# A change to a kernel

A Trainium2 kernel in raw Bass. Each change is traced through the code before it is run; then its result is given, and at the end why.

## The inputs

From the reference program:

~~~python
kernel_name = 'mk_adaln_attn_ffn_d1_seqx_r8_7fd052'
~~~

The reference program's inputs, by name, type and shape:

~~~text
x: float32 [8, 128, 256]
itok_B_0_6: int32 [8]
itok_Bx257_0_4111: int32 [8, 257]
itok_B_37_3939: int32 [8]
L0_cond_W: float32 [256, 256]
L0_cond_A: float32 [8, 16, 256]
L0_cond_Bm: float32 [8, 256, 16]
L0_cond_scalings: float32 [8]
L0_attn_W_in: float32 [8224, 256]
L0_attn_W_out: float32 [256, 2048]
L0_attn_gamma: float32 [2048]
L0_attn_beta: float32 [2048]
L0_attn_D: float32 [32, 64]
L0_cond2_Wq: float32 [256, 256]
L0_cond2_Wk: float32 [128, 256]
L0_cond2_Wv: float32 [128, 256]
L0_cond2_Wo: float32 [256, 256]
L0_cond2_q_norm_scale: float32 [32]
L0_cond2_k_norm_scale: float32 [32]
L0_cond2_k_blocks: float32 [4112, 4, 16, 32]
L0_cond2_v_blocks: float32 [4112, 4, 16, 32]
L0_ffn_w1: float32 [1024, 256]
L0_ffn_w2: float32 [256, 1024]
~~~

## The kernel

This version passes the check below. Parts that the changes do not touch are left out, as marked.

~~~python
from contextlib import ExitStack
import concourse.bass as bass
from concourse import mybir
F32 = mybir.dt.float32
F32R = mybir.dt.float32r
BF16 = mybir.dt.bfloat16
I32 = mybir.dt.int32
ALU = mybir.AluOpType
ACT = mybir.ActivationFunctionType
AX = mybir.AxisListType
P = 128
B, T, DM = 8, 128, 256
TOK = B * T
HALF = TOK // 2
KD = DM // P
H, HP = 32, 64
DI = H * HP
NG = 8
GH = H // NG
GW = GH * HP
FT = DI // P
RANK_ALL = 128
AH, AG, HD = 8, 4, 32
QK = (AH + AG) * HD
KV = 2 * AG * HD
NBLK, BLK = 257, 16
# ... lines 27 to 32 stand in the diff
MAGIC = 12582912.0
NEG = -1.0e30
SM_SCALE = 1.0 / 16.0
TWO_PI = 6.283185307179586
TURN = (6.28125, 0.0019350051879882812, 3.019916050561733e-07)
PI_SAFE = 3.1415925
SKIP = 4096.0
C_ID, C_EYE, C_JM, C_INV, C_P, C_AD, C_TAB, C_GRP, C_N = 0, 128, 1152, 1408, 1424, 1425, 1426, 1434, 1438
# ... lines 41 to 43 left out
    def next(self):
        self.k += 1
        return self.now()
# ... lines 47 to 53 left out
def build(nc, d, out):
    ctx = ExitStack()
    with ctx:
        def sb(name, shape, dt=F32, where=ctx):
            return where.enter_context(nc.sbuf_tensor(name, shape, dt))
# ... lines 59 to 67 left out
        inv_freq = con[:, C_INV:C_INV + 16]
# ... lines 69 to 72 left out
        y_all = sb("y_all", [P, B, DI])
        woutT = sb("woutT", [P, FT, DM])
        gam = sb("gam", [P, 2, FT])
        ones = sb("ones", [P, P])
# ... lines 77 to 79 left out
        pos = sb("pos", [P, 2, B])
# ... lines 81 to 84 left out
        offf = sb("offf", [P, 2, B])
        slotf = sb("slotf", [P, 2, B])
        taddr = sb("taddr", [P, 2, B], I32)
        blk = sb("blk", [P, 2, B], I32)
        blkf = sb("blkf", [P, 2, B])
        key = sb("key", [P, 2, B])
        keyi = sb("keyi", [P, 2, B], I32)
        win = sb("win", [P, 2, B])
# ... lines 93 to 98 stand in the diff
        s_wa, s_alog, s_dec, s_dec0, s_decd = sem("s_wa"), sem("s_alog"), sem("s_dec"), sem("s_dec0"), sem("s_decd")
        s_wbc_in, s_wxz_in = sem("s_wbc_in"), sem("s_wxz_in")
# ... lines 101 to 103 left out
        s_dec_in, s_scan = sem("s_dec_in"), sem("s_scan")
        s_cb, s_g, s_y, s_y_free, s_gate = sem("s_cb"), sem("s_g"), sem("s_y"), sem("s_y_free"), sem("s_gate")
        s_dve, s_xd = sem("s_dve"), sem("s_xd")
        s_taddr, s_blk, s_key, s_keyd, s_keyrow = sem("s_taddr"), sem("s_blk"), sem("s_key"), sem("s_keyd"), sem("s_keyrow")
        s_old, s_win, s_newd = sem("s_old"), sem("s_win"), [sem("s_newd0"), sem("s_newd1")]
        s_kv = [sem(f"s_kv{b}") for b in range(B)]
        s_xtok = [sem("s_xtok0"), sem("s_xtok1")]
        s_w1in, s_w2in, s_wqkv, s_wo_in, s_nrow = sem("s_w1in"), sem("s_w2in"), sem("s_wqkv"), sem("s_wo_in"), sem("s_nrow")
        s_ones, s_betaw, s_betac, s_gamma = sem("s_ones"), sem("s_betaw"), sem("s_betac"), sem("s_gamma")
        s_wss, s_wsum, s_wms, s_wsqrt, s_wq = sem("s_wss"), sem("s_wsum"), sem("s_wms"), sem("s_wsqrt"), sem("s_wq")
        s_qall = sem("s_qall")
        s_ang, s_sin = sem("s_ang"), sem("s_sin")
        s_var, s_std, s_rstd, s_yn = sem("s_var"), sem("s_std"), sem("s_rstd"), sem("s_yn")
        s_tr, s_tr_act, s_tr_dve = sem("s_tr"), sem("s_tr_act"), sem("s_tr_dve")
        s_wout, s_x1, s_x1t, s_x1e = sem("s_wout"), sem("s_x1"), sem("s_x1t"), sem("s_x1e")
        s_qkv, s_sq, s_v, s_msq, s_rms, s_qn, s_rot, s_qk = (sem("s_qkv"), sem("s_sq"), sem("s_v"), sem("s_msq"), sem("s_rms"),
                                                            sem("s_qn"), sem("s_rot"), sem("s_qk"))
# ... lines 121 to 126 left out
        bank = ctx.enter_context(nc.psum_tensor("bank", [P, 8, 512], F32))
        phase1 = ExitStack()
# ... lines 129 to 144 stand in the diff
        th = sb1("th", [P, 2, GW])
        sz = sb1("sz", [P, 2, GW])
        xd = sb1("xd", [P, 2, GW])
        ysum = sb1("ysum", [P, 2, GW])
        zero = sb1("zero", [P, KD])
        d_row = sb1("d_row", [P, DI])
        y_flat = y_all[:].rearrange("p b f -> p (b f)")
        xT = y_flat[:, 0:2048].rearrange("p (k n) -> p k n", k=KD)
        xam = y_flat[:, 2048:3072]
        wcT = y_flat[:, 3072:3584].rearrange("p (k n) -> p k n", k=KD)
        aT = y_flat[:, 3584:3840].rearrange("p (k n) -> p k n", k=KD)
        bT = y_flat[:, 3840:4096]
        wa = y_flat[:, 4096:4352].rearrange("p (k n) -> p k n", k=KD)
        ea = y_flat[0:H, 4352:5376].rearrange("p (b t) -> p b t", b=B)
        decT = y_flat[0:H, 5376:6400].rearrange("p (b t) -> p b t", b=B)
        adi = sb1("adi", [P, B], I32)
        adf = sb1("adf", [P, B])
        scal = sb1("scal", [P, 1])
        amask = sb1("amask", [P, B])
        wa_hi = sb1("wa_hi", [P, KD, P], F32R)
        wa_lo = sb1("wa_lo", [P, KD, P], F32R)
# ... lines 166 to 177 stand in the diff
        wqkv = sb("wqkv", [P, KD, 512])
        woT = sb("woT", [P, KD, DM])
        nrow = sb("nrow", [P, 2, HD])
        rbuf = sb("rbuf", [P, 4 * 2 * QK])
        ang = rbuf[:, 0:128].rearrange("p (b i) -> p b i", b=B)
        kk, ks, r1, r2, r3, rc = (rbuf[:, 128 + 256 * q:384 + 256 * q].rearrange("p (a b i) -> p a b i", a=2, b=B)
                                  for q in range(6))
        trig = sb("trig", [P, 2, B, 16])
        rot = sb("rot", [P, 2, B, 2, 2, 16])
        sq, qn, tsin, tcos = (rbuf[:, 2 * QK * q:2 * QK * (q + 1)].rearrange("p (s n) -> p s n", s=2) for q in range(4))
# ... lines 188 to 193 left out
        kv_old = sb("kv_old", [P, B, KV])
# ... lines 195 to 214 left out
        w2q = sb("w2q", [P, FFT, DM], BF16)
        wss = sb("wss", [P, 2])
        wms = sb("wms", [P, 2])
        wsq = sb("wsq", [P, 2])
# ... lines 219 to 223 left out
        xqT = y_flat[:, 2048:2304].bitcast(BF16).rearrange("p (s k n) -> p s k n", s=2, k=KD)
        gq = fbuf[:, 0:1024].bitcast(BF16).rearrange("p (s n) -> p s n", s=2)
        gqT = fbuf[:, 1024:2048].bitcast(BF16).rearrange("p (s n) -> p s n", s=2)
        o_out = y_flat[:, 2304:2816].rearrange("p (s n) -> p s n", s=2)
        ao_sb = y_flat[:, 2816:3328].rearrange("p (s n) -> p s n", s=2)
        hid = y_flat[:, 8192:10240].rearrange("p (s n) -> p s n", s=2)
        gr = y_flat[:, 10240:11264]
        qz = y_flat[:, 11264:13312].rearrange("p (s g n) -> p s g n", s=2, g=AG)
        w1 = kv_new[:].rearrange("p b n -> p (b n)")
        w2 = kv_old[:].rearrange("p b n -> p (b n)")
        wr = rbuf[:, 1024:3072]
        block = ctx.enter_context(nc.Block())
        def mixer_over(eng):
            eng.wait_ge(s_y, NG * B + 2)
            eng.wait_ge(s_gate, NG * B + 2)
            eng.wait_ge(s_xz_act, NG * B * 2)
            eng.wait_ge(s_wxz, NG)
        @block.sync
        def _(sp):
# ... lines 243 to 254 left out
            sp.dma_start(woutT[:], d["woutT"]).then_inc(s_mid, 16)
            sp.dma_start(gam[:], d["gam"]).then_inc(s_mid, 16)
# ... lines 257 to 259 left out
            sp.dma_start(dec_b[:], dec_d[0:GH].rearrange("h b t -> h (b t)").partition_broadcast(P)).then_inc(s_dec_in, 16)
            with sp.Fori(1, NG) as g:
                sp.wait_ge(s_wbc, g)
                sp.dma_start(wbc[:], d["wbc"][bass.ds(g, 1)].rearrange("o p k n -> (o p) k n")).then_inc(s_wbc_in, 16)
                sp.wait_ge(s_wxz, g)
                sp.dma_start(wxz[:], d["wxz"][bass.ds(g, 1)].rearrange("o p k n -> (o p) k n")).then_inc(s_wxz_in, 16)
                sp.wait_ge(s_scan, g * GH)
                sp.dma_start(dec_b[:], dec_d[bass.ds(g * GH, GH)].rearrange("h b t -> h (b t)").partition_broadcast(P)).then_inc(s_dec_in, 16)
# ... lines 268 to 277 stand in the diff
                sp.dma_start(key_d.rearrange("b t -> t b"), key[:, 1, :]).then_inc(s_keyd, 16)
            sp.wait_ge(s_keyd, 16)
            sp.dma_start(keyrow[:], key_d.rearrange("b t -> (b t)").partition_broadcast(P)).then_inc(s_keyrow, 16)
            sp.dma_start(woT[:], d["woT"]).then_inc(s_wo_in, 16)
            for n in range(B):
# ... lines 283 to 287 left out
                sp.dma_start(new_d[n * T:(n + 1) * T, :], kvrow[:, n % 2, :]).then_inc(s_newd[n % 2], 16)
# ... lines 289 to 294 left out
        def _(pool):
            nc.gpsimd.memset(zero[:], 0.0).then_inc(s_zero, 1)
            pool.wait_ge(s_zero, 1)
            with pool.Fori(0, NG) as g:
                pool.wait_ge(s_wbc_in, g * 16 + 16)
                pool.wait_ge(s_proj, g * 16 + 8)
                nc.gpsimd.tensor_tensor(wbc_hi[:], wbc[:], zero[:].unsqueeze(2).broadcast_to([P, KD, 512]), ALU.add).then_inc(s_hi, 1)
                pool.wait_ge(s_hi, g * 2 + 1)
                nc.gpsimd.tensor_tensor(wbc_lo[:], wbc[:], wbc_hi[:].bitcast(F32), ALU.subtract).then_inc(s_wbc, 1)
                pool.wait_ge(s_wxz_in, g * 16 + 16)
                pool.wait_ge(s_proj, g * 16 + 16)
# ... lines 306 to 329 stand in the diff
                    pool.wait_ge(s_qk, 2 * n - 2)
                for t, dst in enumerate((tsin, tcos)):
                    for a, (lo, heads) in enumerate(((0, AH), (AH * HD, AG))):
                        nc.gpsimd.tensor_tensor(
                            dst[:, s, lo:lo + heads * HD].rearrange("p (h e) -> p h e", e=HD),
                            qn[:, s, lo:lo + heads * HD].rearrange("p (h e) -> p h e", e=HD),
                            rot[:, t, n, a, :, :].rearrange("p u i -> p (u i)").unsqueeze(1).broadcast_to([P, heads, HD]),
                            ALU.mult).then_inc(s_rot, 1)
            pool.wait_ge(s_win, 1)
            pool.wait_ge(s_newd[0], 16 * B // 2)
# ... lines 340 to 345 stand in the diff
                                                 bounds_check=TOK - 1, oob_is_err=False).then_inc(s_kv[b], 16)
            for b in range(3):
                written(b)
            for n in range(B):
# ... lines 350 to 352 left out
                nc.gpsimd.tensor_tensor(qz[:, n % 2, :, :], kqT[:, n % 2, 2 * P:4 * P].unsqueeze(1).broadcast_to([P, AG, 2 * P]),
                                        group_rows.unsqueeze(2).broadcast_to([P, AG, 2 * P]), ALU.mult).then_inc(s_qz, 1)
# ... lines 355 to 357 left out
        def _(act):
            for u in range(4):
                m, half = u % 2, u // 2
                act.wait_ge(s_h0, u + 1)
                nc.scalar.copy(h0hi[:, m, half * HALF:(half + 1) * HALF], bank[:, 2 + u, :]).then_inc(s_h0hi, 1)
# ... lines 363 to 370 left out
            act.wait_ge(s_betaw, 1)
            nc.scalar.copy(betaw[:], bank[0:1, 4, 0:DM]).then_inc(s_betac, 1)
            with act.Fori(0, NG) as g:
# ... lines 374 to 377 left out
                for b in range(B):
                    act.wait_ge(s_y, g * B + b + 1)
                    act.wait_ge(s_xz_free, g * B + b + 7)
# ... lines 381 to 396 stand in the diff
                if n >= 2:
                    act.wait_ge(s_tr, 4 * n - 4)
                act.wait_ge(s_rstd, n + 1)
                nc.scalar.activation(nwt[:, n % 2, :], y_all[:, n, :], ACT.Identity, bias=nmr[:, n % 2:n % 2 + 1],
                                     scale=rstd[:, n % 2:n % 2 + 1]).then_inc(s_yn, 1)
            def squares(n):
# ... lines 403 to 406 left out
                    act.wait_ge(s_newd[s], 16 * (n // 2))
                nc.scalar.activation(sq[:, s, :], bank[:, 7, 0:QK], ACT.Square).then_inc(s_sq, 1)
# ... lines 409 to 418 stand in the diff
                        if n >= 2:
                            act.wait_ge(s_wout, n - 1)
                        nc.scalar.copy(tr[:, n % 2, q * 512:(q + 1) * 512], bank[:, q, :]).then_inc(s_tr_act, 1)
                if n >= 2:
# ... lines 423 to 431 stand in the diff
                act.wait_ge(s_nb, n + 1)
                if n >= 2:
                    act.wait_ge(s_o, 2 * n - 2)
                for h in range(AH):
                    sl = slice(h * NKEY, (h + 1) * NKEY)
                    nc.scalar.activation(nwt[:, s, sl], nwt[:, s, sl], ACT.Exp, bias=nb[:, s, h:h + 1], scale=SM_SCALE,
                                         accum_out=esum[:, s, h:h + 1]).then_inc(s_exp, 1)
# ... lines 439 to 443 left out
            act.wait_ge(s_yn, B)
# ... lines 445 to 447 left out
            for n in range(B + 3):
# ... lines 449 to 455 left out
                if 0 <= n - 1 < B:
# ... lines 457 to 459 left out
                    nc.scalar.copy(oT[:, 1 - s, :, :].rearrange("p k n -> p (k n)"), bank[:, 0, 0:DM]).then_inc(s_ote, 1)
# ... lines 461 to 482 left out
        def _(dve):
# ... lines 484 to 504 left out
            for u in range(4):
# ... lines 506 to 508 left out
                nc.vector.tensor_tensor(h0lo[:, m, sl], bank[:, 2 + u, :], h0hi[:, m, sl].bitcast(F32),
                                        ALU.subtract).then_inc(s_h0lo, 1)
# ... lines 511 to 515 left out
            nc.vector.tensor_scalar(pos[:, 0, :], kvf[:], pcol, -float(WIN), ALU.add, ALU.add).then_inc(s_dve, 1)
            step.next()
            nc.vector.tensor_scalar(pos[:, 1, :], kvf[:], pcol, None, ALU.add).then_inc(s_dve, 1)
            step.next()
            nc.vector.tensor_scalar(thr[:], kvf[:], -1.0, float(WIN), ALU.mult, ALU.add).then_inc(s_dve, 1)
# ... lines 521 to 523 left out
            nc.vector.tensor_scalar(posc[:], pos[:], 0.0, None, ALU.max).then_inc(s_dve, 1)
# ... lines 525 to 529 left out
            nc.vector.tensor_scalar(offi[:], posi[:], BLK - 1, None, ALU.bitwise_and).then_inc(s_dve, 1)
            dve.wait_ge(s_dve, step.next())
            nc.vector.tensor_copy(slotf[:], slot[:]).then_inc(s_dve, 1)
            step.next()
            nc.vector.tensor_copy(offf[:], offi[:]).then_inc(s_dve, 1)
# ... lines 535 to 541 stand in the diff
                    nc.vector.tensor_tensor_scan(decay[:, h, :], dec_b[:, h, :], eye, 0.0, ALU.mult, ALU.add).then_inc(s_scan, 1)
                def finish(b):
# ... lines 544 to 546 left out
                    nc.vector.tensor_tensor(ysum[:, s, :], bank[:, 6 + s, 0:GW], xd[:, s, :], ALU.add).then_inc(s_y_free, 1)
                    dve.wait_ge(s_xz_free, g * B + b + 9)
                    dve.wait_ge(s_y_free, g * B + b + 3)
                    nc.vector.scalar_tensor_tensor(
                        y_all[:, b, bass.ds(g * GW, GW)], ysum[:, s, :], 0.5, sz[:, s, :],
                        ALU.mult, ALU.mult).then_inc(s_gate, 1)
                for b in range(B):
                    s = b % 2
                    dve.wait_ge(s_y, g * B + b + 1)
                    if b == 0:
                        dve.wait_ge(s_scan, g * GH + GH)
                    dve.wait_ge(s_cb, g * B + b + 1)
                    nc.vector.tensor_tensor(
                        gT[:, s, :, :].rearrange("s (i e) t -> s e i t", e=2),
                        bank[:, 2 + 2 * s:4 + 2 * s, 0:256].rearrange("s e (i t) -> s e i t", t=T),
                        decay[:, :, b * T:(b + 1) * T].rearrange("s (i e) t -> s e i t", e=2),
                        ALU.mult).then_inc(s_g, 1)
                    dve.wait_ge(s_gate, g * B + b + 1)
                    dve.wait_ge(s_xz_act, g * 16 + b * 2 + 2)
                    nc.vector.tensor_tensor(xd[:, s, :], bank[:, b % 2, 0:GW], d_row[:, bass.ds(g * GW, GW)],
                                            ALU.mult).then_inc(s_xd, 1)
                    nc.vector.scalar_tensor_tensor(sz[:, s, :], th[:, s, :], 1.0, bank[:, b % 2, GW:2 * GW],
# ... lines 569 to 640 stand in the diff
                    dve.wait_ge(s_rms, n - 1)
                dve.wait_ge(s_sq, n + 1)
                nc.vector.tensor_reduce(ss[:, s, :], sq[:, s, :].rearrange("p (h e) -> p h e", e=HD), AX.X,
                                        ALU.add).then_inc(s_dve, 1)
                dve.wait_ge(s_dve, step.next())
                nc.vector.tensor_scalar(msq[:, s, :], ss[:, s, :], 1.0 / HD, RMS_EPS, ALU.mult, ALU.add).then_inc(s_msq, 1)
                dve.wait_ge(s_rms, n + 1)
                nc.vector.reciprocal(rinv[:, s, :], rms[:, s, :]).then_inc(s_dve, 1)
# ... lines 649 to 652 left out
                nc.vector.tensor_tensor(qn[:, s, :].rearrange("p (h e) -> p h e", e=HD),
                                        bank[:, 7, 0:QK].rearrange("p (h e) -> p h e", e=HD),
                                        rinv[:, s, :].unsqueeze(2).broadcast_to([P, AH + AG, HD]), ALU.mult).then_inc(s_qn, 1)
            def rotate(n):
# ... lines 657 to 664 left out
                for u, op in ((0, ALU.subtract), (1, ALU.add)):
# ... lines 666 to 668 left out
            def winner(hf, b):
                nc.vector.scalar_tensor_tensor(hit[:], keyrow[:], key[:, hf, b:b + 1], order[:], ALU.is_equal,
                                               ALU.mult).then_inc(s_dve, 1)
# ... lines 672 to 679 stand in the diff
                nc.vector.tensor_scalar(wr, wr, MAGIC, 1.0, ALU.subtract, ALU.min).then_inc(s_wq, 1)
                dve.wait_ge(s_wq, 3 * a + 2)
                nc.vector.tensor_scalar(q[:].rearrange("p k n -> p (k n)"), wr, -1.0, None, ALU.max).then_inc(s_wq, 1)
                dve.wait_ge(s_wq, 3 * a + 3)
            for n in range(B + 1):
# ... lines 685 to 690 left out
                if n:
                    dve.wait_ge(s_wout, n)
                    dve.wait_ge(s_xtok[(n - 1) % 2], 16 * ((n - 1) // 2 + 1))
                    nc.vector.tensor_tensor(x1[:, n - 1, :], bank[:, 4 + (n - 1) % 2, 0:DM], x_tok[:, (n - 1) % 2, :],
                                            ALU.add).then_inc(s_x1, 1)
# ... lines 696 to 704 stand in the diff
                    nc.vector.tensor_tensor(wn2[:], wn[:], wms[:], ALU.mult).then_inc(s_dve, 1)
                    dve.wait_ge(s_dve, step.next())
                    nc.vector.tensor_tensor(wn[:], wn2[:], wsq[:], ALU.add).then_inc(s_dve, 1)
                    dve.wait_ge(s_dve, step.next())
                    nc.vector.tensor_scalar(irms[:], wn[:], 0.5, None, ALU.mult).then_inc(s_dve, 1)
                    dve.wait_ge(s_dve, step.next())
# ... lines 711 to 730 stand in the diff
                s = n % 2
                if n >= 2:
                    dve.wait_ge(s_max, 8 * n - 8)
                nc.vector.tensor_scalar(maskb[:, s, :], jm, thr[:, n:n + 1], NEG, ALU.is_lt, ALU.mult).then_inc(s_dve, 1)
# ... lines 735 to 738 left out
                for h in range(AH):
                    dve.wait_ge(s_sc, 4 * n + h // 2 + 1)
                    nc.vector.tensor_tensor_reduce(
                        out=nwt[:, s, h * NKEY:(h + 1) * NKEY], in0=bank[:, 1 + h // 2, (h % 2) * NKEY:(h % 2 + 1) * NKEY],
                        in1=maskb[:, s, :], scale=1.0, scalar=NEG, op0=ALU.add, op1=ALU.max,
                        accum_out=mx[:, s, h:h + 1]).then_inc(s_max, 1)
# ... lines 745 to 747 left out
                nc.vector.tensor_scalar(nb[:, s, :], mx[:, s, :], -SM_SCALE, None, ALU.mult).then_inc(s_nb, 1)
            def quantised(src, dst, rounded, which, n, done):
                nc.vector.tensor_reduce(amax[:, which, n:n + 1], src, AX.X, ALU.max, apply_absolute_value=True).then_inc(s_dve, 1)
                dve.wait_ge(s_dve, step.next())
                nc.vector.tensor_scalar(amax[:, which, n:n + 1], amax[:, which, n:n + 1], Q_EPS, 1.0 / 127.0, ALU.max,
                                        ALU.mult).then_inc(s_dve, 1)
                dve.wait_ge(s_dve, step.next())
                nc.vector.reciprocal(qscale[:, which, n:n + 1], amax[:, which, n:n + 1]).then_inc(s_dve, 1)
                step.next()
                nc.vector.tensor_tensor(back[:, which, n:n + 1], amax[:, which, n:n + 1], irms[:, which:which + 1],
                                        ALU.mult).then_inc(s_dve, 1)
                dve.wait_ge(s_dve, step.next())
                nc.vector.tensor_scalar(rounded, src, qscale[:, which, n:n + 1], MAGIC, ALU.mult, ALU.add).then_inc(done, 1)
                dve.wait_ge(done, 2 * n + 1)
                nc.vector.tensor_scalar(dst, rounded, MAGIC, None, ALU.subtract).then_inc(done, 1)
            dve.wait_ge(s_yn, B)
            dve.wait_ge(s_x1, B)
            masked(0)
            for n in range(B + 3):
                s = n % 2
                if 0 <= n - 1 < B:
# ... lines 769 to 772 left out
                    nc.vector.reciprocal(ersum[:, t, :], esum[:, t, :]).then_inc(s_dve, 1)
# ... lines 774 to 780 left out
                    for c in range(2):
                        nc.vector.tensor_tensor(o_heads[:, c], pv_heads[:, c, c], sums[:, c].unsqueeze(3).broadcast_to([P, 2, 2, HD]),
# ... lines 783 to 788 stand in the diff
                        dve.wait_ge(s_xq, 2 * n - 4)
                    quantised(ao_sb[:, 1 - s, :], xq[:, n - 1, :], xr[:, 1 - s, :], 0, n - 1, s_xq)
# ... lines 791 to 803 left out
                if 0 <= n - 3 < B:
# ... lines 805 to 808 left out
                    nc.vector.scalar_tensor_tensor(o_out[:, t, :], bank[:, 0, 0:DM], back[:, 1, m:m + 1], x1[:, m, :],
                                                   ALU.mult, ALU.add).then_inc(s_fin, 1)
        @block.tensor
        def _(pe):
# ... lines 813 to 844 left out
            with pe.Fori(0, NG) as g:
# ... lines 846 to 867 left out
                for b in range(B):
# ... lines 869 to 875 left out
                    for k in range(KD):
                        nc.tensor.matmul(bank[:, b % 2, :], h0hi[:, k, ts], wxz_hi[:, k, :], start=k == 0, stop=False)
                        nc.tensor.matmul(bank[:, b % 2, :], h0hi[:, k, ts], wxz_lo[:, k, :], start=False, stop=False)
                        last = nc.tensor.matmul(bank[:, b % 2, :], h0lo[:, k, ts], wxz_hi[:, k, :], start=False, stop=k == KD - 1)
# ... lines 880 to 883 left out
                    for i in range(2):
                        for e in range(2):
                            rows = slice(e * HP, (e + 1) * HP)
                            last = nc.tensor.matmul(bank[:, 2 + 2 * s + e, i * T:(i + 1) * T],
                                                    bcT[rows, i, ts], bcT[rows, 2 + i, ts], start=True, stop=True)
                    last.then_inc(s_cb, 1)
# ... lines 890 to 896 stand in the diff
                    if n:
                        pe.wait_ge(s_tr_act, 2 * n) if q < 2 else pe.wait_ge(s_tr_dve, 2 * n)
                    for c in range(4 * q, 4 * q + 4):
                        last = nc.tensor.transpose(bank[:, q, (c % 4) * P:(c % 4 + 1) * P], nwt[:, n % 2, c * P:(c + 1) * P], ident)
                    last.then_inc(s_tr, 1)
            def project(n):
                s = n % 2
                pe.wait_ge(s_tr_act, 2 * n + 2)
# ... lines 905 to 911 stand in the diff
                nc.tensor.matmul(bank[:, 4 + s, 0:DM], ones[0:1, :], betaw[:], start=False, stop=True).then_inc(s_wout, 1)
            def qkv(n):
                pe.wait_ge(s_x1e, n + 1)
                if n:
                    pe.wait_ge(s_qn, n)
# ... lines 917 to 932 stand in the diff
                        pe.wait_ge(s_x1e, n - 1)
# ... lines 934 to 936 left out
                if n + 1 < B:
# ... lines 938 to 943 stand in the diff
                    pe.wait_ge(s_qn, B)
# ... lines 945 to 951 left out
                for c, src in enumerate((kv_old[:, n, 0:P], kv_new[:, n, 0:P], q_all[:, n, 0:P], q_all[:, n, P:2 * P])):
# ... lines 953 to 1048 left out
def _layout(i):
# ... lines 1050 to 1066 left out
    w_in = i["L0_attn_W_in"]
# ... lines 1068 to 1106 left out
~~~

## The check

Each version is built for the chip and then run in the instruction-level simulator with its race detector on. The run must end, and the outputs must be finite and agree with the reference within bounds. A version can fail by a data race, a semaphore race, a deadlock, NaN or inf, wrong values, a read of memory that it has not written, or a refusal by the build. The simulator fills memory that was never written with NaN and refuses most reads of bytes that still belong to an earlier tile. The race detector takes semaphore waits and drains, with what follows from them, as order. Queue order serves between TensorE's matmuls and transposes, except in the row-tile case below; on another engine it does not order a compute instruction's write after an earlier compute instruction's read, whatever the distance. It also counts as data races, when nothing orders them, two engines on one PSUM bank and 32-partition quadrant, reads included; two matmuls from different row tiles of one tiling mode into one bank and quadrant; and two Pool instructions in which different Q7 cores both read or both write the same 16 partitions, the cores being counted from each operand's start partition. A wait on an engine's compute instruction covers its earlier compute instructions. Most reads of SBUF or PSUM bytes last written under another tensor's name are refused, padding included.

## Change 1, to the kernel above

~~~diff
--- before.py
+++ after.py
@@ -27,6 +27,7 @@
 CACHE_ROWS = 16 * NBLK * BLK
 WIN = 128
 NKEY = 2 * WIN
+EARLY = 5
 FF = 1024
 FFT = FF // P
 LN_EPS, RMS_EPS, Q_EPS = 1e-5, 1e-6, 1e-5
@@ -93,6 +94,12 @@
         wz = sb("wz", [P, 2, B])
         wini = sb("wini", [P, 2, B], I32)
         thr = sb("thr", [P, B])
+        st = sb("st", [P, 2, 4, 6])
+        mv = sb("mv", [P, 2, 2])
+        var = sb("var", [P, 2])
+        std = sb("std", [P, 2])
+        rstd = sb("rstd", [P, 2])
+        nmr = sb("nmr", [P, 2])
         s_front, s_front2, s_con, s_mid, s_late = sem("s_front"), sem("s_front2"), sem("s_con"), sem("s_mid"), sem("s_late")
         s_xa, s_xam = sem("s_xa"), sem("s_xam")
         s_h0, s_h0hi, s_h0lo = sem("s_h0"), sem("s_h0hi"), sem("s_h0lo")
@@ -129,16 +136,16 @@
         ctx.enter_context(phase1)
         def sb1(name, shape, dt=F32):
             return sb(name, shape, dt, phase1)
-        h0hi = sb1("h0hi", [P, KD, TOK], F32R)
-        h0lo = sb1("h0lo", [P, KD, TOK], F32R)
+        dec_b = sb1("dec_b", [P, GH, B * T])
         wbc = sb1("wbc", [P, KD, 512])
         wxz = sb1("wxz", [P, KD, 512])
         wbc_hi = sb1("wbc_hi", [P, KD, 512], F32R)
         wbc_lo = sb1("wbc_lo", [P, KD, 512], F32R)
+        h0hi = sb1("h0hi", [P, KD, TOK], F32R)
+        h0lo = sb1("h0lo", [P, KD, TOK], F32R)
         wxz_hi = sb1("wxz_hi", [P, KD, 512], F32R)
         wxz_lo = sb1("wxz_lo", [P, KD, 512], F32R)
         bcT = sb1("bcT", [P, 4, TOK])
-        dec_b = sb1("dec_b", [P, GH, B * T])
         decay = sb1("decay", [P, GH, B * T])
         gT = sb1("gT", [P, 2, GH, T])
         x_sb = sb1("x_sb", [P, 2, GW])
@@ -166,12 +173,6 @@
         phase1.close()
         nwt = sb("nwt", [P, 2, DI])
         tr = sb("tr", [P, 2, DI])
-        st = sb("st", [P, 2, 4, 6])
-        mv = sb("mv", [P, 2, 2])
-        var = sb("var", [P, 2])
-        std = sb("std", [P, 2])
-        rstd = sb("rstd", [P, 2])
-        nmr = sb("nmr", [P, 2])
         x_tok = sb("x_tok", [P, 2, DM])
         x1 = sb("x1", [P, B, DM])
         x1T = sb("x1T", [P, 2, KD, P])
@@ -268,10 +269,10 @@
             mixer_over(sp)
             for n in range(2):
                 sp.dma_start(x_tok[:, n, :], d["x"][n]).then_inc(s_xtok[n], 16)
+            sp.dma_start(wqkv[:], d["wqkv"]).then_inc(s_wqkv, 16)
             sp.dma_start(w1, d["w1"]).then_inc(s_w1in, 16)
             sp.dma_start(w2, d["w2"]).then_inc(s_w2in, 16)
             sp.dma_start(nrow[:].rearrange("p a n -> p (a n)"), d["nrow"].partition_broadcast(P)).then_inc(s_nrow, 16)
-            sp.dma_start(wqkv[:], d["wqkv"]).then_inc(s_wqkv, 16)
             sp.dma_start(order[:], d["order"].partition_broadcast(P)).then_inc(s_keyrow, 16)
             sp.wait_ge(s_key, 1)
             with nc.allow_non_contiguous_dma(reason="1024 words, once"):
@@ -306,24 +307,25 @@
                 nc.gpsimd.tensor_tensor(wxz_hi[:], wxz[:], zero[:].unsqueeze(2).broadcast_to([P, KD, 512]), ALU.add).then_inc(s_hi, 1)
                 pool.wait_ge(s_hi, g * 2 + 2)
                 nc.gpsimd.tensor_tensor(wxz_lo[:], wxz[:], wxz_hi[:].bitcast(F32), ALU.subtract).then_inc(s_wxz, 1)
+            pool.wait_ge(s_betaw, 1)
+            nc.gpsimd.tensor_tensor(woutT[:], woutT[:], gam[:, 0, :].unsqueeze(2).broadcast_to([P, FT, DM]),
+                                    ALU.mult).then_inc(s_gamma, 1)
             pool.wait_ge(s_taddr, 1)
             for hf in range(2):
                 for b in range(B):
                     nc.gpsimd.indirect_dma_start(blk[:, hf, b:b + 1], None, d["tables"],
                                                  bass.IndirectOffsetOnAxis(ap=taddr[:, hf, b:b + 1], axis=0),
                                                  bounds_check=B * NBLK - 1, oob_is_err=False).then_inc(s_blk, 16)
-            pool.wait_ge(s_betaw, 1)
-            nc.gpsimd.tensor_tensor(woutT[:], woutT[:], gam[:, 0, :].unsqueeze(2).broadcast_to([P, FT, DM]),
-                                    ALU.mult).then_inc(s_gamma, 1)
             mixer_over(pool)
-            pool.wait_ge(s_key, 1)
-            pool.wait_ge(s_wq, 6)
-            for b in range(B):
-                nc.gpsimd.indirect_dma_start(kv_old[:, b, :], None, d["cache"],
-                                             bass.IndirectOffsetOnAxis(ap=keyi[:, 0, b:b + 1], axis=0),
-                                             bounds_check=CACHE_ROWS - 1, oob_is_err=False).then_inc(s_old, 16)
             for n in range(B):
                 s = n % 2
+                if n == 2:
+                    pool.wait_ge(s_key, 1)
+                    pool.wait_ge(s_wq, 6)
+                    for b in range(B):
+                        nc.gpsimd.indirect_dma_start(kv_old[:, b, :], None, d["cache"],
+                                                     bass.IndirectOffsetOnAxis(ap=keyi[:, 0, b:b + 1], axis=0),
+                                                     bounds_check=CACHE_ROWS - 1, oob_is_err=False).then_inc(s_old, 16)
                 pool.wait_ge(s_qn, n + 1)
                 pool.wait_ge(s_sin, 1)
                 if n >= 2:
@@ -340,6 +342,10 @@
             pool.wait_ge(s_newd[1], 16 * B // 2)
             pool.wait_ge(s_old, 16 * B)
             def written(b):
+                if b == EARLY:
+                    pool.wait_ge(s_win, 2)
+                if b == B - 1:
+                    pool.wait_ge(s_win, 3)
                 for hf, dst in enumerate((kv_old, kv_new)):
                     nc.gpsimd.indirect_dma_start(dst[:, b, :], None, new_d,
                                                  bass.IndirectOffsetOnAxis(ap=wini[:, hf, b:b + 1], axis=0),
@@ -381,16 +387,6 @@
                     act.wait_ge(s_proj, g * 16 + b + 25)
                     nc.scalar.copy(x_sb[:, b % 2, :], bank[:, b % 2, 0:GW]).then_inc(s_xz_act, 1)
                     nc.scalar.activation(th[:, b % 2, :], bank[:, b % 2, GW:2 * GW], ACT.Tanh, scale=0.5).then_inc(s_xz_act, 1)
-            mixer_over(act)
-            act.wait_ge(s_ang, 1)
-            nc.scalar.activation(trig[:].rearrange("p a b i -> p (a b i)"), rc.rearrange("p a b i -> p (a b i)"),
-                                 ACT.Sin).then_inc(s_sin, 1)
-            act.wait_ge(s_sin, 1)
-            for a, (w, w_in) in enumerate(((w1, s_w1in), (w2, s_w2in))):
-                act.wait_ge(w_in, 16)
-                if a:
-                    act.wait_ge(s_wss, 1)
-                nc.scalar.activation(wr, w, ACT.Square, accum_out=wss[:, a:a + 1]).then_inc(s_wss, 1)
             def normed(n):
                 act.wait_ge(s_var, n + 1)
                 nc.scalar.activation(std[:, n % 2:n % 2 + 1], var[:, n % 2:n % 2 + 1], ACT.Sqrt).then_inc(s_std, 1)
@@ -409,10 +405,18 @@
                 nc.scalar.copy(kvrow[:, s, P:2 * P], bank[:, 7, QK:512]).then_inc(s_v, 1)
                 act.wait_ge(s_msq, n + 1)
                 nc.scalar.activation(rms[:, s, :], msq[:, s, :], ACT.Sqrt).then_inc(s_rms, 1)
+            def weights_squared():
+                for a, (w, w_in) in enumerate(((w1, s_w1in), (w2, s_w2in))):
+                    act.wait_ge(w_in, 16)
+                    if a:
+                        act.wait_ge(s_wss, 1)
+                    nc.scalar.activation(wr, w, ACT.Square, accum_out=wss[:, a:a + 1]).then_inc(s_wss, 1)
+            act.wait_ge(s_scan, NG * GH)
             normed(0)
-            act.wait_ge(s_wms, 1)
-            nc.scalar.activation(wsq[:], wms[:], ACT.Sqrt).then_inc(s_wsqrt, 1)
             for n in range(B + 1):
+                if n == 2:
+                    act.wait_ge(s_wms, 1)
+                    nc.scalar.activation(wsq[:], wms[:], ACT.Sqrt).then_inc(s_wsqrt, 1)
                 if n < B:
                     for q in range(2):
                         act.wait_ge(s_tr, 4 * n + q + 1)
@@ -423,9 +427,16 @@
                     squares(n - 2)
                 if n + 1 < B:
                     normed(n + 1)
+                if n == 0:
+                    act.wait_ge(s_ang, 1)
+                    nc.scalar.activation(trig[:].rearrange("p a b i -> p (a b i)"), rc.rearrange("p a b i -> p (a b i)"),
+                                         ACT.Sin).then_inc(s_sin, 1)
                 if n:
                     act.wait_ge(s_x1t, n)
                     nc.scalar.copy(x1T[:, (n - 1) % 2, :, :].rearrange("p k n -> p (k n)"), bank[:, 6, 0:DM]).then_inc(s_x1e, 1)
+                if n == 1:
+                    act.wait_ge(s_sin, 1)
+                    weights_squared()
             squares(B - 1)
             def exps(n):
                 s = n % 2
@@ -535,7 +546,27 @@
             dve.wait_ge(s_dve, step.next())
             nc.vector.tensor_tensor(taddr[:], slotf[:], table_of.unsqueeze(1).broadcast_to([P, 2, B]),
                                     ALU.add).then_inc(s_taddr, 1)
-            with dve.Fori(0, NG) as g:
+            def stats(n):
+                s = n % 2
+                if n >= 2:
+                    dve.wait_ge(s_std, n - 1)
+                for c in range(4):
+                    nc.vector.bn_stats(st[:, s, c, :], y_all[:, n, c * 512:(c + 1) * 512]).then_inc(s_dve, 1)
+                    v = step.next()
+                dve.wait_ge(s_dve, v)
+                nc.vector.bn_aggr(mv[:, s, :], st[:, s, :, :].rearrange("p c n -> p (c n)")).then_inc(s_dve, 1)
+                dve.wait_ge(s_dve, step.next())
+                nc.vector.tensor_scalar(var[:, s:s + 1], mv[:, s, 1:2], LN_EPS, None, ALU.add).then_inc(s_var, 1)
+            def invert(n):
+                s = n % 2
+                if n >= 2:
+                    dve.wait_ge(s_yn, n - 1)
+                dve.wait_ge(s_std, n + 1)
+                nc.vector.reciprocal(rstd[:, s:s + 1], std[:, s:s + 1]).then_inc(s_dve, 1)
+                dve.wait_ge(s_dve, step.next())
+                nc.vector.scalar_tensor_tensor(nmr[:, s:s + 1], mv[:, s, 0:1], -1.0, rstd[:, s:s + 1],
+                                               ALU.mult, ALU.mult).then_inc(s_rstd, 1)
+            def group(g, beside=lambda b: None):
                 dve.wait_ge(s_dec_in, g * 16 + 16)
                 dve.wait_ge(s_g, g * B + 2)
                 for h in range(GH):
@@ -569,72 +600,63 @@
                                                    ALU.add, ALU.mult).then_inc(s_xz_free, 1)
                     if b:
                         finish(b - 1)
+                    beside(b)
                 finish(B - 1)
+            with dve.Fori(0, NG - 1) as g:
+                group(g)
+            def early(b):
+                if b in (2, 4):
+                    dve.wait_ge(s_gate, (NG - 1) * B + b // 2 + 2)
+                    stats(b // 2 - 1)
+                if b == 6:
+                    dve.wait_ge(s_blk, 16 * 2 * B)
+                    nc.vector.tensor_copy(blkf[:], blk[:]).then_inc(s_dve, 1)
+                    dve.wait_ge(s_dve, step.next())
+                    nc.vector.scalar_tensor_tensor(key[:], blkf[:], float(BLK), offf[:], ALU.mult, ALU.add).then_inc(s_dve, 1)
+                    dve.wait_ge(s_dve, step.next())
+                    nc.vector.tensor_copy(keyi[:], key[:]).then_inc(s_key, 1)
+                if b == B - 1:
+                    invert(0)
+            group(NG - 1, early)
             mixer_over(dve)
-            dve.wait_ge(s_blk, 16 * 2 * B)
-            nc.vector.tensor_copy(blkf[:], blk[:]).then_inc(s_dve, 1)
-            dve.wait_ge(s_dve, step.next())
-            nc.vector.scalar_tensor_tensor(key[:], blkf[:], float(BLK), offf[:], ALU.mult, ALU.add).then_inc(s_dve, 1)
-            dve.wait_ge(s_dve, step.next())
-            nc.vector.tensor_copy(keyi[:], key[:]).then_inc(s_key, 1)
-            def stats(n):
-                s = n % 2
-                if n >= 2:
-                    dve.wait_ge(s_std, n - 1)
-                for c in range(4):
-                    nc.vector.bn_stats(st[:, s, c, :], y_all[:, n, c * 512:(c + 1) * 512]).then_inc(s_dve, 1)
+            def angles():
+                nc.vector.tensor_tensor(ang, pos[:, 1, :].unsqueeze(2).broadcast_to([P, B, 16]),
+                                        inv_freq.unsqueeze(1).broadcast_to([P, B, 16]), ALU.mult).then_inc(s_dve, 1)
+                dve.wait_ge(s_dve, step.next())
+                for a in range(2):
+                    nc.vector.tensor_scalar(r1[:, a], ang, 1.0 / TWO_PI, 0.25 * a, ALU.mult, ALU.add).then_inc(s_dve, 1)
                     v = step.next()
                 dve.wait_ge(s_dve, v)
-                nc.vector.bn_aggr(mv[:, s, :], st[:, s, :, :].rearrange("p c n -> p (c n)")).then_inc(s_dve, 1)
-                dve.wait_ge(s_dve, step.next())
-                nc.vector.tensor_scalar(var[:, s:s + 1], mv[:, s, 1:2], LN_EPS, None, ALU.add).then_inc(s_var, 1)
-            def invert(n):
-                s = n % 2
-                if n >= 2:
-                    dve.wait_ge(s_yn, n - 1)
-                dve.wait_ge(s_std, n + 1)
-                nc.vector.reciprocal(rstd[:, s:s + 1], std[:, s:s + 1]).then_inc(s_dve, 1)
-                dve.wait_ge(s_dve, step.next())
-                nc.vector.scalar_tensor_tensor(nmr[:, s:s + 1], mv[:, s, 0:1], -1.0, rstd[:, s:s + 1],
-                                               ALU.mult, ALU.mult).then_inc(s_rstd, 1)
-            stats(0)
-            nc.vector.tensor_tensor(ang, pos[:, 1, :].unsqueeze(2).broadcast_to([P, B, 16]),
-                                    inv_freq.unsqueeze(1).broadcast_to([P, B, 16]), ALU.mult).then_inc(s_dve, 1)
-            dve.wait_ge(s_dve, step.next())
-            for a in range(2):
-                nc.vector.tensor_scalar(r1[:, a], ang, 1.0 / TWO_PI, 0.25 * a, ALU.mult, ALU.add).then_inc(s_dve, 1)
-                v = step.next()
-            dve.wait_ge(s_dve, v)
-            nc.vector.tensor_scalar(ks, r1, MAGIC, None, ALU.add).then_inc(s_dve, 1)
-            dve.wait_ge(s_dve, step.next())
-            nc.vector.tensor_scalar(kk, ks, MAGIC, None, ALU.subtract).then_inc(s_dve, 1)
-            dve.wait_ge(s_dve, step.next())
-            for a in range(2):
-                nc.vector.scalar_tensor_tensor(r2[:, a], kk[:, a], -TURN[0], ang, ALU.mult, ALU.add).then_inc(s_dve, 1)
-                v = step.next()
-            dve.wait_ge(s_dve, v)
-            nc.vector.scalar_tensor_tensor(r3, kk, -TURN[1], r2, ALU.mult, ALU.add).then_inc(s_dve, 1)
-            dve.wait_ge(s_dve, step.next())
-            nc.vector.scalar_tensor_tensor(r1, kk, -TURN[2], r3, ALU.mult, ALU.add).then_inc(s_dve, 1)
-            dve.wait_ge(s_dve, step.next())
-            for a in range(2):
-                nc.vector.tensor_scalar(r2[:, a], r1[:, a], TWO_PI / 4 * a, None, ALU.add).then_inc(s_dve, 1)
-                v = step.next()
-            dve.wait_ge(s_dve, v)
-            nc.vector.tensor_scalar(rc, r2, PI_SAFE, -PI_SAFE, ALU.min, ALU.max).then_inc(s_ang, 1)
-            invert(0)
-            dve.wait_ge(s_nrow, 16)
-            nc.vector.tensor_scalar(nrow[:], nrow[:], 1.0, None, ALU.add).then_inc(s_dve, 1)
-            dve.wait_ge(s_sin, 1)
-            dve.wait_ge(s_dve, step.next())
-            for t in range(2):
+                nc.vector.tensor_scalar(ks, r1, MAGIC, None, ALU.add).then_inc(s_dve, 1)
+                dve.wait_ge(s_dve, step.next())
+                nc.vector.tensor_scalar(kk, ks, MAGIC, None, ALU.subtract).then_inc(s_dve, 1)
+                dve.wait_ge(s_dve, step.next())
                 for a in range(2):
-                    for u in range(2):
-                        nc.vector.tensor_tensor(rot[:, t, :, a, u, :], trig[:, t, :, :],
-                                                nrow[:, a, u * 16:(u + 1) * 16].unsqueeze(1).broadcast_to([P, B, 16]),
-                                                ALU.mult).then_inc(s_dve, 1)
-                        v = step.next()
-            dve.wait_ge(s_dve, v)
+                    nc.vector.scalar_tensor_tensor(r2[:, a], kk[:, a], -TURN[0], ang, ALU.mult, ALU.add).then_inc(s_dve, 1)
+                    v = step.next()
+                dve.wait_ge(s_dve, v)
+                nc.vector.scalar_tensor_tensor(r3, kk, -TURN[1], r2, ALU.mult, ALU.add).then_inc(s_dve, 1)
+                dve.wait_ge(s_dve, step.next())
+                nc.vector.scalar_tensor_tensor(r1, kk, -TURN[2], r3, ALU.mult, ALU.add).then_inc(s_dve, 1)
+                dve.wait_ge(s_dve, step.next())
+                for a in range(2):
+                    nc.vector.tensor_scalar(r2[:, a], r1[:, a], TWO_PI / 4 * a, None, ALU.add).then_inc(s_dve, 1)
+                    v = step.next()
+                dve.wait_ge(s_dve, v)
+                nc.vector.tensor_scalar(rc, r2, PI_SAFE, -PI_SAFE, ALU.min, ALU.max).then_inc(s_ang, 1)
+            def rotations():
+                dve.wait_ge(s_nrow, 16)
+                nc.vector.tensor_scalar(nrow[:], nrow[:], 1.0, None, ALU.add).then_inc(s_dve, 1)
+                dve.wait_ge(s_sin, 1)
+                dve.wait_ge(s_dve, step.next())
+                for t in range(2):
+                    for a in range(2):
+                        for u in range(2):
+                            nc.vector.tensor_tensor(rot[:, t, :, a, u, :], trig[:, t, :, :],
+                                                    nrow[:, a, u * 16:(u + 1) * 16].unsqueeze(1).broadcast_to([P, B, 16]),
+                                                    ALU.mult).then_inc(s_dve, 1)
+                            v = step.next()
+                dve.wait_ge(s_dve, v)
             def qk_norm(n):
                 s = n % 2
                 if n >= 2:
@@ -672,8 +694,11 @@
                 dve.wait_ge(s_dve, step.next())
                 nc.vector.reduce_max(win[:, hf, b:b + 1], hit[:], AX.X).then_inc(s_dve, 1)
                 dve.wait_ge(s_dve, step.next())
-            dve.wait_ge(s_wsum, 1)
-            nc.vector.tensor_scalar(wms[:], bank[:, 5, 0:2], 1.0 / (FF * DM), Q_EPS, ALU.mult, ALU.max).then_inc(s_wms, 1)
+            def winners(b0, b1):
+                nc.vector.tensor_scalar(wz[:, :, b0:b1], win[:, :, b0:b1], 0.0, SKIP, ALU.is_equal, ALU.mult).then_inc(s_dve, 1)
+                dve.wait_ge(s_dve, step.next())
+                nc.vector.scalar_tensor_tensor(wini[:, :, b0:b1], win[:, :, b0:b1], -1.0, wz[:, :, b0:b1],
+                                               ALU.add, ALU.add).then_inc(s_win, 1)
             def round_weights(a, w, q):
                 nc.vector.tensor_scalar(wr, w, wrms[:, a:a + 1], MAGIC, ALU.mult, ALU.add).then_inc(s_wq, 1)
                 dve.wait_ge(s_wq, 3 * a + 1)
@@ -696,9 +721,16 @@
                 if n >= 2:
                     qk_norm(n - 2)
                 if n + 1 < B:
-                    stats(n + 1)
+                    if n:
+                        stats(n + 1)
                     invert(n + 1)
                 if n == 0:
+                    angles()
+                if n == 1:
+                    rotations()
+                    dve.wait_ge(s_wsum, 1)
+                    nc.vector.tensor_scalar(wms[:], bank[:, 4, 0:2], 1.0 / (FF * DM), Q_EPS, ALU.mult, ALU.max).then_inc(s_wms, 1)
+                if n == 2:
                     dve.wait_ge(s_wsqrt, 1)
                     nc.vector.reciprocal(wn[:], wsq[:]).then_inc(s_dve, 1)
                     dve.wait_ge(s_dve, step.next())
@@ -711,20 +743,22 @@
                     nc.vector.reciprocal(wrms[:], irms[:]).then_inc(s_dve, 1)
                     dve.wait_ge(s_dve, step.next())
                     round_weights(0, w1, w1q)
+                if n == 3:
+                    round_weights(1, w2, w2q)
+                if 2 <= n < 2 + EARLY:
                     dve.wait_ge(s_keyrow, 32)
-                if n == 1:
-                    round_weights(1, w2, w2q)
-                if n < B:
-                    winner(0, n)
-                    winner(1, n)
-                if n == B - 1:
-                    nc.vector.tensor_scalar(wz[:], win[:], 0.0, SKIP, ALU.is_equal, ALU.mult).then_inc(s_dve, 1)
-                    dve.wait_ge(s_dve, step.next())
-                    nc.vector.scalar_tensor_tensor(wini[:], win[:], -1.0, wz[:], ALU.add, ALU.add).then_inc(s_win, 1)
+                    winner(0, n - 2)
+                    winner(1, n - 2)
+                if n == 1 + EARLY:
+                    winners(0, EARLY)
                 if n >= 2:
                     rotate(n - 2)
             qk_norm(B - 1)
             rotate(B - 1)
+            for b in range(EARLY, B - 1):
+                winner(0, b)
+                winner(1, b)
+            winners(EARLY, B - 1)
             dve.wait_ge(s_dve, step.now())
             nc.vector.tensor_copy(identb[:], ident).then_inc(s_qall, 1)
             def masked(n):
@@ -783,6 +817,10 @@
                                                 ALU.mult).then_inc(s_o, 1)
                 if n + 1 < B:
                     masked(n + 1)
+                if n == 0:
+                    winner(0, B - 1)
+                    winner(1, B - 1)
+                    winners(B - 1, B)
                 if 0 <= n - 1 < B:
                     dve.wait_ge(s_aoe, n)
                     if n >= 3:
@@ -890,7 +928,6 @@
                     if b:
                         mix(b - 1)
                 mix(B - 1)
-            mixer_over(pe)
             def transposed(n):
                 pe.wait_ge(s_yn, n + 1)
                 for q in range(4):
@@ -905,7 +942,7 @@
                 pe.wait_ge(s_tr_dve, 2 * n + 2)
                 if n >= 2:
                     pe.wait_ge(s_x1, n - 1)
-                if n == 1:
+                if n == 2:
                     pe.wait_ge(s_wms, 1)
                 for c in range(FT):
                     nc.tensor.matmul(bank[:, 4 + s, 0:DM], tr[:, s, c * P:(c + 1) * P], woutT[:, c, :], start=c == 0, stop=False)
@@ -917,16 +954,15 @@
                 for k in range(KD):
                     last = nc.tensor.matmul(bank[:, 7, :], x1T[:, n % 2, k, :], wqkv[:, k, :], start=k == 0, stop=k == KD - 1)
                 last.then_inc(s_qkv, 1)
+            transposed(0)
             pe.wait_ge(s_gamma, 1)
             pe.wait_ge(s_betac, 1)
-            transposed(0)
-            pe.wait_ge(s_wss, 2)
-            pe.wait_ge(s_ones, 1)
-            nc.tensor.matmul(bank[:, 5, 0:2], ones[:], wss[:], start=True, stop=True).then_inc(s_wsum, 1)
-            pe.wait_ge(s_wqkv, 16)
+            mixer_over(pe)
             for n in range(B + 1):
                 if n < B:
                     project(n)
+                if n == 1:
+                    pe.wait_ge(s_wqkv, 16)
                 if n:
                     pe.wait_ge(s_x1, n)
                     if n >= 2:
@@ -938,6 +974,9 @@
                     transposed(n + 1)
                 if n:
                     qkv(n - 1)
+                if n == 1:
+                    pe.wait_ge(s_wss, 2)
+                    nc.tensor.matmul(bank[:, 4, 0:2], ones[:], wss[:], start=True, stop=True).then_inc(s_wsum, 1)
             def keys(n):
                 pe.wait_ge(s_kv[n], 32)
                 if n == 0:
~~~

### Trace

1. Hunks, in order.
- `EARLY = 5`.
- `st, mv, var, std, rstd, nmr` move from after `phase1.close()` to permanent space.
- `dec_b` becomes the first phase-1 buffer; `h0hi`, `h0lo` move behind `wbc_lo`.
- SP: the `wqkv` DMA is issued earlier.
- Pool: the `woutT` scaling goes before the `blk` gathers; the `kv_old` gathers, with `s_key` and `s_wq` 6, move inside the product loop at `n == 2`; `written` waits `s_win` 2 and 3.
- ACT: `mixer_over` is removed, `wait_ge(s_scan, NG * GH)` added, Sin goes to n=0, `weights_squared` to the end of n=1, `wsq` to n=2.
- DVE: group 7 is peeled with `early`; `angles` at n=0, `rotations` and `wms` (now bank 4) at n=1, `round_weights(0)` at n=2, `round_weights(1)` at n=3; winners are split.
- PE: `transposed(0)` goes before `mixer_over(pe)`; the `wss` matmul moves to bank 4 at n=1; `s_ones` wait is dropped.

2. Does `nwt` land on live bytes when `normed(0)` runs early? `dec_b` is 4 * 1024 * 4 = 16384 bytes, first in phase 1. `nwt` is 2 * 2048 * 4 = 16384, first after the close. They coincide exactly. The last reads of `dec_b` are the 32 scans, and ACT waits `s_scan` 32. DVE had waited `s_dec_in` before those scans, so the last DMA has landed too. `tr` (16384 bytes) covers `wbc, wxz, wbc_hi, wbc_lo`, 4096 each. Its first write waits on `s_tr`, raised by PE after its last group. PE's reads of `wbc_lo` and `wxz_lo` follow Pool's last reads of `wbc` and `wxz`, provided PE waits for those products; its group waits are left out.

3. PE writes banks 0 to 3 in `transposed(0)` after `s_yn` 1. That comes from ACT, after its last `th` read, and after `s_rstd` 1 from `invert(0)`. `invert(0)` stands in `beside(7)`, behind the b=7 reads of banks 4, 5 and 1 and every earlier DVE read. `finish(7)` reads bank 7, untouched by the transposes. A wait on the later DVE instruction covers these. No PSUM conflict arises there.

4. `early(2)` waits `s_gate` 56 + 3 = 59. Each `finish(b)` in group g brings the count to g*8 + b + 3, by its partner wait `g * B + b + 1` for two batches back. So 59 is `finish(0)` of group 7, and 60 at b=4 is `finish(1)`. `stats(0)` and `stats(1)` read finished rows. At b=6 `s_blk` 256 comes from Pool, whose gathers depend only on `s_betaw`, `s_taddr` and its group loop, which ends on projections of group 6. No cycle.

5. ACT lost `mixer_over`. Its first new phase-2 write beyond `nwt` and `tr` is `trig`, after `s_ang` 1. DVE runs `angles` behind `mixer_over(dve)`, which waits `s_y, s_gate, s_xz_act, s_wxz`; the order carries over. PE's dropped `s_ones` is covered whichever compute engine wrote `ones` in the prologue, since `mixer_over(pe)` takes counts from DVE, ACT and Pool.

6. Bank 4: `project(0)` wrote it, DVE read it for `x1(0)`, and PE waits `s_x1` 1 at n=1 before the `wss` matmul. DVE reads `bank[:, 4, 0:2]` after `s_wsum` 1, and `project(2)` waits `s_wms` 1. Ordered.

7. Progress around n=1 and n=2. DVE n=1 runs `stats(2)`, `invert(2)`, then `rotations`, then waits `s_wsum`. PE needs `s_yn` 3 for `transposed(2)`, which `invert(2)` has already enabled, and `s_x1e` 1 and `s_wss` 2, both from ACT n=1. ACT n=2 waits `s_wms`, raised by DVE at n=1. Pool n=2 waits `s_wq` 6, raised at DVE n=3; DVE's `rotate(0)` and `rotate(1)` need only Pool n=0 and n=1. No deadlock shows.

8. Scratch aliasing. `wr = rbuf[:, 1024:3072]` is unchanged. `sq, qn, tsin, tcos` cut `rbuf` at 2 * QK = 768: `sq` 0:768, `qn` 768:1536, `tsin` 1536:2304, `tcos` 2304:3072. So `wr` covers columns 1024:1536 of `qn` and all of `tsin` and `tcos`. Are all users of `wr` still finished before the first `qn`?

9. Formerly `round_weights(0, ...)` ran at n=0 and `round_weights(1, ...)` at n=1, ahead of `qk_norm(0)` at n=2. Now trip n=2 reads, in program order: `if n >= 2: qk_norm(n - 2)`, then `invert(3)`, then the `n == 2` block with `round_weights(0, w1, w1q)`, then `rotate(0)`.
 - `qk_norm(0)` writes `qn[:, 0, :]`, columns 768:1152, and raises `s_qn` to 1.
 - Pool's n=0 trip waits `s_qn` 1 and `s_sin` 1, both met. It reads `qn[:, 0, 0:384]` and writes `tsin[:, 0]`, 1536:1920, and `tcos[:, 0]`, 2304:2688.
 - DVE goes on to `tensor_scalar(wr, w, wrms..., MAGIC, ...)` over 1024:3072.

10. Does a wait between close it? From `qk_norm(0)` to the `wr` write, the printed waits are `s_std` (in `stats(3)`, `invert(3)`), `s_yn`, `s_wsqrt` and `s_dve`. `s_wsqrt` and `s_yn` come from ACT, which waits neither on `s_rot` nor on anything Pool does after `s_qn`. The wait for Pool's products belongs to `rotate(0)`, later in the trip. Pool's wait on `s_wq` 6 stands at its n=2, after products 0 and 1. Hence nothing orders Pool's read of 1024:1152 or its writes of `tsin`/`tcos` with DVE's write of `wr`.

11. The values suffer as well: `wr` also serves as source of the second and third rounding steps, so Pool's `tsin` may enter `w1q`, and head columns 256:384 of `qn` slot 0 may be replaced by rounded weights. At n=3 `round_weights(1, w2, w2q)` does the same against Pool's trip n=1, whose `qn[:, 1]` is 1152:1536, wholly inside `wr`.

12. Remaining places. `weights_squared` writes `wr` at ACT n=1 after `s_sin`; DVE reaches `qk_norm(0)` only after `s_wsum`, so that use is ordered. The winners' ranges 0:5, 5:7, 7:8 match `s_win` 1, 2, 3 and the waits in `written`.

13. Weighing: the early normalisation and bank reuse close by their waits. The delayed weight rounding overlaps live `qn`, `tsin` and `tcos` with no order against Pool, on every schedule. The race detector should report this first, before any comparison of values.

Verdict before the run: it fails with a data race (chance of passing: 5 in 100).

### Result

The version failed with a data race.

~~~text
RaceCondition: Single-core race (core 0)
WRITE(rbuf) without proper synchronization with prior op READ(rbuf) which is Pool instruction #66, but this WRITE is only synchronized with Pool instructions through #46.
Prior Instruction I-256 :  PL TensorTensor out=[dt.float32@rbuf_set+2560:[[3072, 128], [1, 128]]] in=[dt.float32@rbuf_set+1024:[[3072, 128], [1, 128]], dt.float32@rot_set+544:[[1024, 128], [0, 4], [1, 32]]] op=AluOpType.mult  update:S[s_rot]++1
Current Instruction I-1514 : DVE TensorScalarPtr wait:S[s_dve]>=67 out=[dt.float32@rbuf_set+1024:[[3072, 128], [1, 2048]]] in=[dt.float32@kv_new_set:[[2048, 128], [1, 2048]], dt.float32@wrms_set:[[2, 128], [1, 1]], 12582912] op0=AluOpType.mult reverse0=False op1=AluOpType.add reverse1=False apply_transpose=False is_tensor_scalar_addr=False is_scalar_tensor_tensor=False is_tensor_tensor_scan=False negate_second_output=False  update:S[s_wq]++1
~~~

## Trying a fix

Steps 9 to 11 found it: Pool #66 reads `qn` slot 0 at 1024 for `tcos` at 2560, while DVE I-1514, synchronized through #46, writes `wr` at 1024. Each rounding must follow its trip's `rotate`, through `s_qk`, since `rotate` still needs `tsin` and `tcos`.

~~~diff
--- before.py
+++ after.py
@@ -743,7 +743,4 @@
                     nc.vector.reciprocal(wrms[:], irms[:]).then_inc(s_dve, 1)
                     dve.wait_ge(s_dve, step.next())
-                    round_weights(0, w1, w1q)
-                if n == 3:
-                    round_weights(1, w2, w2q)
                 if 2 <= n < 2 + EARLY:
                     dve.wait_ge(s_keyrow, 32)
@@ -754,4 +751,11 @@
                 if n >= 2:
                     rotate(n - 2)
+                if n in (2, 3):
+                    dve.wait_ge(s_rot, 4 * n - 4)
+                    dve.wait_ge(s_qk, 2 * n - 2)
+                    if n == 2:
+                        round_weights(0, w1, w1q)
+                    else:
+                        round_weights(1, w2, w2q)
             qk_norm(B - 1)
             rotate(B - 1)
~~~

At n=2 and n=3 the four products per trip and the likely two rotations per trip, the count Pool also waits for, finish before `wr` is written. Pool's next products need `s_qn` from the following trip, after the last `s_wq` wait; Pool's third trip needs `s_wq` 6, reached at n=3 without it, so no cycle. A wrong `s_qk` count, or a later fault in the split winners, remains possible. Chance of passing: 77 in 100.

The patched version passed the check.

The run bears out the order: each rounding now follows its trip's products and rotation, so `qn`, `tsin` and `tcos` are read before `wr` overwrites them; it was not run on a chip. The patch cures the fault. "Each rounding must follow its trip's `rotate`" is too strong: both before `qk_norm(0)` would also do. The `s_rot` wait likely repeats one in left-out `rotate`, and the `s_qk` count is partly inferred. Pool's `kv_old` gathers now wait for `rotate(1)`.

## Why change 1 failed

The deciding rule, that accesses by two engines to the same bytes need order when one of them is a write, comes from the check's text and the message. Before the change, DVE's program order, with its `s_wq` waits and Pool's wait on `s_qn`, protected these lines: the roundings ran at n = 0 and n = 1, ahead of the first `qn`. The values could go wrong on a chip too: the Trainium skill's page "Trainium Architecture — The Big Picture" calls unsynchronised access by two engines a real hazard.

The trace in hindsight. The forecast before the first run was right. Steps 8 to 10 decided it: the `rbuf` columns, the order in trip n = 2, and the missing wait on Pool.

Step 3 is false in "after its last `th` read": ACT writes `th` and reads `bank`. The order it claims still holds.

Step 5 on `s_ones` and step 10's claim that ACT waits on nothing Pool does after `s_qn` rest partly on left-out lines. For the race, the message settles the latter: DVE's write was not synchronised with Pool's read.

Step 11's second overlap, `round_weights(1, w2, w2q)` against Pool's n = 1 products, was not reported. The patched version orders it too, by placing that rounding behind `rotate(1)` and the same waits.

To carry over. When work that uses a scratch view is moved in a software pipeline, list every other view of the same buffer by column range. Check that each use of a shared column that conflicts with the moved work is ordered against it, either before it or after it.
